# Reordering the weight-folding setup: bounds before folded products, Gram blocks scaled on the scalar engine, early token statistics moved later

A Trainium2 kernel in raw Bass, reviewed for correctness before it was run.

## The reference

~~~python
import numpy as np
import jax
import jax.numpy as jnp
def _softmax(x, axis=-1):
    return jax.nn.softmax(x, axis=axis)
def _gelu(x):
    return jax.nn.gelu(x, approximate=True)
def _silu(x):
    return jax.nn.silu(x)
def _sigmoid(x):
    return jax.nn.sigmoid(x)
def _layernorm(x, axis=-1, eps=1e-05):
    m = jnp.mean(x, axis=axis, keepdims=True)
    v = jnp.var(x, axis=axis, keepdims=True)
    return (x - m) / jnp.sqrt(v + eps)
def _scatter_add(tgt, idx, src, axis=0):
    return tgt.at[idx].add(src)
def _segment_sum(src, seg, n):
    return jax.ops.segment_sum(src, seg, n)
kernel_name = 'mk_sandwich_d1_jaxref_r4_8ac30d'
def setup_inputs(seed: int=0):
    np.random.seed(seed)
    _w = jnp.asarray
    def _L0_attn_setup():
        import jax, jax.numpy as jnp
        import numpy as np
        B, S, E, H, L = (2, 512, 512, 16, 128)
        HD = E // H
        def _reference_tuple_inner(x, Wq, Wdkv, Wuk, Wuv, ln_g, ln_b, Wo_h, Wo, bo):
            Bx, Sx, Ex = x.shape
            xh = x.reshape(Bx, Sx, H, HD).transpose(0, 2, 1, 3)
            c = jnp.einsum('bhsd,hld->bhsl', xh, Wdkv)
            mu = c.mean(-1, keepdims=True)
            var = c.var(-1, keepdims=True)
            c = (c - mu) * jax.lax.rsqrt(var + 1e-05)
            c = c * ln_g[None, :, None, :] + ln_b[None, :, None, :]
            absorbed = jnp.einsum('hij,hlj->hil', Wq, Wuk)
            q_lat = jnp.einsum('bhsd,hdl->bhsl', xh, absorbed)
            scores = jnp.einsum('bhsl,bhtl->bhst', q_lat, c)
            scores = scores * (1.0 / np.sqrt(L).astype(np.float32))
            mask = jnp.tril(jnp.ones((Sx, Sx), dtype=bool))
            scores = jnp.where(mask, scores, -jnp.inf)
            w = jax.nn.softmax(scores, axis=-1)
            v = jnp.einsum('bhsl,hld->bhsd', c, Wuv)
            oh = jnp.einsum('bhst,bhtd->bhsd', w, v)
            oh = jnp.einsum('bhsd,hed->bhse', oh, Wo_h)
            o = oh.transpose(0, 2, 1, 3).reshape(Bx, Sx, Ex)
            out = o @ Wo.T + bo
            return (out, c)
        key = jax.random.key(seed)
        ks = jax.random.split(key, 8)
        sd = 0.02
        return {'x': jax.random.normal(ks[0], (B, S, E), jnp.float32), 'Wq': jax.random.normal(ks[1], (H, HD, HD), jnp.float32) * sd, 'Wdkv': jax.random.normal(ks[2], (H, L, HD), jnp.float32) * sd, 'Wuk': jax.random.normal(ks[3], (H, L, HD), jnp.float32) * sd, 'Wuv': jax.random.normal(ks[4], (H, L, HD), jnp.float32) * sd, 'ln_g': jnp.ones((H, L), jnp.float32), 'ln_b': jnp.zeros((H, L), jnp.float32), 'Wo_h': jax.random.normal(ks[5], (H, HD, HD), jnp.float32) * sd, 'Wo': jax.random.normal(ks[6], (E, E), jnp.float32) * sd, 'bo': jnp.zeros((E,), jnp.float32)}
    _L0_attn_in = _L0_attn_setup()
    def _L0_ffn_setup():
        import jax, jax.numpy as jnp
        import numpy as np
        HIDDEN = 512
        INTER = 2048
        B, S = (4, 256)
        def _qmatmul(x, w_int8, scale):
            y = jnp.einsum('bsh,ho->bso', x, w_int8.astype(x.dtype))
            return y * scale
        key = jax.random.key(seed)
        ks = jax.random.split(key, 7)
        x = jax.random.normal(ks[0], (B, S, HIDDEN), dtype=jnp.float32)
        w_gate = jax.random.randint(ks[1], (HIDDEN, INTER), -128, 128, dtype=jnp.int32).astype(jnp.int8)
        w_up = jax.random.randint(ks[2], (HIDDEN, INTER), -128, 128, dtype=jnp.int32).astype(jnp.int8)
        w_down = jax.random.randint(ks[3], (INTER, HIDDEN), -128, 128, dtype=jnp.int32).astype(jnp.int8)
        s_gate = jax.random.uniform(ks[4], (INTER,), dtype=jnp.float32) * 0.02 + 0.001
        s_up = jax.random.uniform(ks[5], (INTER,), dtype=jnp.float32) * 0.02 + 0.001
        s_down = jax.random.uniform(ks[6], (HIDDEN,), dtype=jnp.float32) * 0.02 + 0.001
        return {'x': x, 'w_gate': w_gate, 'w_up': w_up, 'w_down': w_down, 's_gate': s_gate, 's_up': s_up, 's_down': s_down}
    _L0_ffn_in = _L0_ffn_setup()
    _d = {'L0_attn_x': _L0_attn_in['x'], 'L0_attn_Wq': _L0_attn_in['Wq'], 'L0_attn_Wdkv': _L0_attn_in['Wdkv'], 'L0_attn_Wuk': _L0_attn_in['Wuk'], 'L0_attn_Wuv': _L0_attn_in['Wuv'], 'L0_attn_ln_g': _L0_attn_in['ln_g'], 'L0_attn_ln_b': _L0_attn_in['ln_b'], 'L0_attn_Wo_h': _L0_attn_in['Wo_h'], 'L0_attn_Wo': _L0_attn_in['Wo'], 'L0_attn_bo': _L0_attn_in['bo'], 'L0_ffn_w_gate': _L0_ffn_in['w_gate'], 'L0_ffn_w_up': _L0_ffn_in['w_up'], 'L0_ffn_w_down': _L0_ffn_in['w_down'], 'L0_ffn_s_gate': _L0_ffn_in['s_gate'], 'L0_ffn_s_up': _L0_ffn_in['s_up'], 'L0_ffn_s_down': _L0_ffn_in['s_down']}
    _x0 = _d['L0_attn_x']
    _d['L0_attn_x'] = jax.random.normal(jax.random.fold_in(jax.random.key(seed), 1), (4, 512, 512), dtype=_x0.dtype)
    del _x0
    return _d
def reference(L0_attn_x, L0_attn_Wq, L0_attn_Wdkv, L0_attn_Wuk, L0_attn_Wuv, L0_attn_ln_g, L0_attn_ln_b, L0_attn_Wo_h, L0_attn_Wo, L0_attn_bo, L0_ffn_w_gate, L0_ffn_w_up, L0_ffn_w_down, L0_ffn_s_gate, L0_ffn_s_up, L0_ffn_s_down):
    def _L0_attn_ref(x, Wq, Wdkv, Wuk, Wuv, ln_g, ln_b, Wo_h, Wo, bo):
        import jax, jax.numpy as jnp
        import numpy as np
        B, S, E, H, L = (2, 512, 512, 16, 128)
        HD = E // H
        def _reference_tuple_inner(x, Wq, Wdkv, Wuk, Wuv, ln_g, ln_b, Wo_h, Wo, bo):
            Bx, Sx, Ex = x.shape
            xh = x.reshape(Bx, Sx, H, HD).transpose(0, 2, 1, 3)
            c = jnp.einsum('bhsd,hld->bhsl', xh, Wdkv)
            mu = c.mean(-1, keepdims=True)
            var = c.var(-1, keepdims=True)
            c = (c - mu) * jax.lax.rsqrt(var + 1e-05)
            c = c * ln_g[None, :, None, :] + ln_b[None, :, None, :]
            absorbed = jnp.einsum('hij,hlj->hil', Wq, Wuk)
            q_lat = jnp.einsum('bhsd,hdl->bhsl', xh, absorbed)
            scores = jnp.einsum('bhsl,bhtl->bhst', q_lat, c)
            scores = scores * (1.0 / np.sqrt(L).astype(np.float32))
            mask = jnp.tril(jnp.ones((Sx, Sx), dtype=bool))
            scores = jnp.where(mask, scores, -jnp.inf)
            w = jax.nn.softmax(scores, axis=-1)
            v = jnp.einsum('bhsl,hld->bhsd', c, Wuv)
            oh = jnp.einsum('bhst,bhtd->bhsd', w, v)
            oh = jnp.einsum('bhsd,hed->bhse', oh, Wo_h)
            o = oh.transpose(0, 2, 1, 3).reshape(Bx, Sx, Ex)
            out = o @ Wo.T + bo
            return (out, c)
        return _reference_tuple_inner(x, Wq, Wdkv, Wuk, Wuv, ln_g, ln_b, Wo_h, Wo, bo)[0]
    def _L0_ffn_ref(x, w_gate, w_up, w_down, s_gate, s_up, s_down):
        import jax, jax.numpy as jnp
        import numpy as np
        HIDDEN = 512
        INTER = 2048
        B, S = (4, 256)
        def _qmatmul(x, w_int8, scale):
            y = jnp.einsum('bsh,ho->bso', x, w_int8.astype(x.dtype))
            return y * scale
        gate = jax.nn.silu(_qmatmul(x, w_gate, s_gate))
        up = _qmatmul(x, w_up, s_up)
        fuse = gate * up
        return _qmatmul(fuse, w_down, s_down)
    x = L0_attn_x
    x = x + _layernorm(_L0_attn_ref(_layernorm(x, axis=-1), L0_attn_Wq, L0_attn_Wdkv, L0_attn_Wuk, L0_attn_Wuv, L0_attn_ln_g, L0_attn_ln_b, L0_attn_Wo_h, L0_attn_Wo, L0_attn_bo), axis=-1)
    x = x + _layernorm(_L0_ffn_ref(_layernorm(x, axis=-1), L0_ffn_w_gate, L0_ffn_w_up, L0_ffn_w_down, L0_ffn_s_gate, L0_ffn_s_up, L0_ffn_s_down), axis=-1)
    return x
_drawn_inputs = setup_inputs
def setup_inputs(seed=0):
    import zlib
    import numpy as np
    out = dict(_drawn_inputs(seed))
    spreads = {'L0_attn_ln_g': (1.0, 0.6), 'L0_attn_ln_b': (0.0, 0.759), 'L0_attn_bo': (0.0, 0.1)}
    factors = {'L0_attn_Wq': 8.0,
     'L0_attn_Wdkv': 4.811,
     'L0_attn_Wuk': 8.0,
     'L0_attn_Wuv': 3.682,
     'L0_attn_Wo_h': 3.725,
     'L0_attn_Wo': 3.603}
    for name, (base, spread) in spreads.items():
        noise = np.random.default_rng([zlib.crc32(name.encode()), seed]).standard_normal(out[name].shape)
        drawn = base * np.exp(spread * noise) if base else spread * noise
        out[name] = jnp.asarray(drawn.astype(out[name].dtype))
    for name, factor in factors.items():
        out[name] = (out[name] * factor).astype(out[name].dtype)
    return out
~~~

## The kernel before

This version passed the check below.

Parts that the change does not touch are left out, as marked.

~~~python
import math
from contextlib import ExitStack
import concourse.bass as bass
from concourse import mybir
P = 128
BATCH, SEQ, EMB = 4, 512, 512
HEADS, HD, LAT = 16, 32, 128
INTER = 2048
TOKENS = BATCH * SEQ
TILES = TOKENS // P
SEQ_TILES = SEQ // P
UNITS = BATCH * HEADS
GROUPS = EMB // P
GH = P // HD
ITILES = INTER // P
CHUNK = 512
CTILES = CHUNK // P
STACK = 3 * HD
EPS = 1e-5
VH = HD + 1
VW = 2 * VH
X2_SCALE = 2048.0
KEY_BOUND = 256.0
VALUE_BOUND = 2048.0
LATENT_MAX = 11.5
FUSE_BOUND = 32000.0
RAW_BOUND = 2.0 ** 16
NEG = -1e30
EARLY = 2
SETUP_PE = ["mean", "wukT", "wuvT", "vecT", "bdqT", "bdoT", "A", "U", "G", "M", "N", "keybound", "keybias",
            "vb", "valuebound", "woT0", "woT1", "woT2", "woT3", "fuseT", "bo", "fuseall"]
SETUP_DVE = ["ones", "bdzero", "gmnzero", "Wc", "wukT", "vecT", "bdqT", "gA", "bA", "absA", "gU", "bU",
             "absU", "bounds", "G", "M", "N", "keybias", "vb", "fusemax", "done", "fusered", "fusebound"]
SETUP_ACT = ["wuvT", "bdoT", "woT0", "woT1", "woT2", "woT3", "bo"]
def nth(order, name):
    return order.index(name) + 1
class Step:
    def __init__(self, unit, loop, const):
        self.unit, self.loop, self.const = unit, loop, const
    def minus(self, lag):
        return Step(self.unit, self.loop, self.const - lag)
    def times(self, k, plus=0):
        whole = k * self.const + plus
        return whole if self.loop is None else self.loop * (k * self.unit) + whole
    @property
    def parity(self):
        return self.const % 2
    @property
    def slot(self):
        return self.const % 4
    @property
    def batch(self):
        q = self.const // self.unit
        return q if self.loop is None else self.loop + q
    @property
    def sub(self):
        return self.const % self.unit
def wait(eng, sem, value):
    if isinstance(value, int) and value <= 0:
        return
    eng.wait_ge(sem, value)
def wait_apart(eng, sem, value, tally):
    if isinstance(value, int) and value <= 0:
        return
    eng.wait_ge(sem, value)
    eng.sem_inc(tally, 1)
def pipelined(eng, n, unit, stages, peel=4):
    deepest = max(lag for lag, _ in stages)
    def step(s, base):
        for lag, fn in stages:
            at = s.minus(lag)
            if base is None or 0 <= base - lag < n:
                fn(at)
    for s in range(peel):
        step(Step(unit, None, s), s)
    with eng.Fori(peel // unit, n // unit) as loop:
        for u in range(unit):
            step(Step(unit, loop, u), None)
    for s in range(n, n + deepest):
        step(Step(unit, None, s), s)
def block_kernel(nc, x, Wq, Wdkv, Wuk, Wuv, ln_g, ln_b, Wo_h, Wo, bo, w_gate, w_up, w_down,
                 s_gate, s_up, s_down, out):
    f32, f16, bf16 = mybir.dt.float32, mybir.dt.float16, mybir.dt.bfloat16
    ALU, ACT, AX = mybir.AluOpType, mybir.ActivationFunctionType, mybir.AxisListType
    ctx = ExitStack()
    with ctx:
        def sb(name, shape, dt):
            return ctx.enter_context(nc.sbuf_tensor(name, shape, dt))
        def sem(name):
            return ctx.enter_context(nc.semaphore(name))
# ... lines 91 to 106 left out
        GMN = sb("GMN", [P, GROUPS, 3, P], f32)
# ... lines 108 to 111 left out
        TMP = sb("TMP", [P, 10 * EMB], f32)
        Q = sb("Q", [P, UNITS * SEQ_TILES * STACK], f16)
        K = sb("K", [P, UNITS * SEQ_TILES * STACK], f16)
        V = sb("V", [P, UNITS * SEQ_TILES * VW], f16)
        O = sb("O", [P, UNITS * SEQ_TILES * HD], f32)
# ... lines 117 to 133 left out
        wo_nat = carve(O, 2560, [GROUPS, EMB])
        bdqT = carve(O, 4608, [GROUPS, P])
        bdoT = carve(O, 5120, [GROUPS, P])
        wukT = carve(O, 5632, [GROUPS, P])
        wuvT = carve(O, 6144, [GROUPS, P])
        wc = carve(O, 6656, [EMB])
        vb_sb = carve(O, 7168, [GROUPS, P])
        vec_rows = carve(O, 7680, [P])
        gA, bA, absA, gU, bU, absU = (carve(V, EMB * n, [EMB]) for n in range(6))
        p_x = carve(TMP, 0, [4, EMB])
        p_ln = carve(TMP, 2048, [4, EMB])
# ... lines 145 to 147 left out
        p_value = carve(O, 3072, [4, EMB])
        gmn_flat = GMN[:, :, :, :].rearrange("p g m c -> p (g m c)")
        prob = carve(TMP, 0, [2, 1280])
        prob_parts = carve(TMP, 2560, [2, 2, 1280], f16)
# ... lines 152 to 158 left out
        o_parts = gmn_flat[:, 0:2 * EMB].bitcast(f16).rearrange("p (b h c) -> p b h c", b=2, h=2)
        w_gu = V[:, 0:2 * GROUPS * INTER].rearrange("p (m k n) -> p m k n", m=2, k=GROUPS)
        x2T = K[:, 0:2 * GROUPS * TOKENS].rearrange("p (h k t) -> p (h k) t", h=2, k=GROUPS)
        fused = Q[:, 0:2 * ITILES * CHUNK].rearrange("p (h i t) -> p h i t", h=2, i=ITILES)
        w_dn = Q[:, 2 * ITILES * CHUNK:3 * ITILES * CHUNK].rearrange("p (i n) -> p i n", i=ITILES)
        f_silu = carve(TMP, 0, [2, CHUNK])
        f_prod = carve(TMP, 1024, [2, CHUNK])
        f_y = carve(TMP, 2048, [2, EMB])
        f_out = WoT[:, :, :]
        SCORE_AT = [(2, 384), (3, 0), (2, 0), (1, 0)]
        SHIFTED_AT = [(4, 0), (5, 0), (6, 0), (5, 384)]
        PROB_AT = [0, 512, 1024, 896]
        PS = ctx.enter_context(nc.psum_tensor("PS", [P, 8, 512], f32))
        def bank(n):
            return PS[:, n, :]
        def bank16(n):
            return PS[:, n, :].bitcast(f16)
        pv = PS[:, 7, 0:SEQ_TILES * VH].rearrange("p (s c) -> p s c", c=VH)
        def by_head(ap):
            return ap.rearrange("p (h c) -> p h c", c=HD)
        tally = sem("tally")
        consts_ready = sem("consts_ready")
        wdkv_in = sem("wdkv_in")
        heads_in = sem("heads_in")
        vecs_in = sem("vecs_in")
        blockdiag_in = sem("blockdiag_in")
        wo_in = sem("wo_in")
        rows_in = sem("rows_in")
        setup_pe = sem("setup_pe")
        setup_dve = sem("setup_dve")
        setup_act = sem("setup_act")
        setup_chain = sem("setup_chain")
        p_x_in = [sem(f"p_x_in{n}") for n in range(4)]
        p_stats_chain = sem("p_stats_chain")
        p_stats = sem("p_stats")
        p_rstd = sem("p_rstd")
        p_shift = sem("p_shift")
# ... lines 196 to 273 left out
        PRIMED = 2
# ... lines 275 to 279 left out
        def arrived(eng, sems, t):
            eng.wait_ge(sems[t.slot], (t.batch + 1) * 16)
        def across(r):
            return r.unsqueeze(2).to_broadcast([P, HEADS, HD])
        block = ctx.enter_context(nc.Block())
        @block.sync
        def _(sp):
            sp.dma_start(by_head(wdkv_sb), Wdkv.rearrange("h l d -> l h d")).then_inc(wdkv_in, 16)
            sp.dma_start(by_head(wuk_sb), Wuk.rearrange("h l d -> l h d")).then_inc(heads_in, 16)
            sp.dma_start(by_head(wuv_sb), Wuv.rearrange("h l d -> l h d")).then_inc(heads_in, 16)
            for n, v in enumerate((ln_g, ln_b, s_gate.rearrange("(c p) -> c p", p=P),
                                   s_up.rearrange("(c p) -> c p", p=P))):
                sp.dma_start(vec_rows[16 * n:16 * n + 16, :], v).then_inc(vecs_in, 16)
            sp.wait_ge(setup_dve, nth(SETUP_DVE, "bdzero"))
            for a in range(GH):
                for dst, w in ((bdq, Wq), (bdo, Wo_h)):
                    sp.dma_start(dst[HD * a:HD * a + HD, :, HD * a:HD * a + HD],
                                 w.rearrange("(g a) i j -> a i g j", a=GH)[a]).then_inc(blockdiag_in, 16)
            sp.dma_start(wo_nat, Wo.rearrange("(m p) n -> p m n", p=P)).then_inc(wo_in, 16)
            sp.dma_start(bo_all[:, :], bo.partition_broadcast(P)).then_inc(rows_in, 16)
            sp.dma_start(sdown[:, :], s_down.partition_broadcast(P)).then_inc(rows_in, 16)
            def load_x(dst, buffer, sems, t):
# ... lines 302 to 322 left out
        def _(pool):
# ... lines 324 to 363 left out
            pool.wait_ge(attended, 4)
            for m, w in enumerate((w_gate, w_up)):
                pool.dma_start(w_gu[:, m, :, :], w.rearrange("(k p) n -> p k n", p=P)).then_inc(wffn_in, 16)
            pool.dma_start(w_dn, w_down.rearrange("(i p) n -> p i n", p=P)).then_inc(wffn_in, 16)
# ... lines 368 to 384 left out
            with pool.Fori(0, BATCH) as c:
# ... lines 386 to 391 left out
                                           fused[:, 0, bass.ds(i, 1), :].rearrange("p a t -> p (a t)"),
                                           ALU.subtract).then_inc(flo_ready, 1)
                for u in range(CTILES):
                    t = c * CTILES + u
                    st = small[:, u % 2, :]
                    wait_apart(pool, y_stats, t + 1, tally)
                    pool.tensor_scalar(st[:, 8:9], st[:, 7:8], EPS, None, ALU.add).then_inc(y_pool, 1)
                    pool.wait_ge(y_pool, t * 2 + 1)
                    pool.wait_ge(y_ln, t + 1)
                    pool.tensor_tensor(st[:, 9:10], st[:, 8:9], halfneg[:, :], ALU.pow).then_inc(y_pool, 1)
                    wait_apart(pool, y_pool, t * 2 + 2, tally)
                    pool.tensor_scalar(st[:, 10:11], st[:, 6:7], st[:, 9:10], -1.0, ALU.mult, ALU.mult)\
                        .then_inc(y_rstd, 1)
        @block.scalar
        def _(act):
            for name, n, dst in (("wuvT", 2, wuvT), ("bdoT", 4, bdoT)):
                act.wait_ge(setup_pe, nth(SETUP_PE, name))
                act.activation(dst.rearrange("p g c -> p (g c)"), bank(n), ACT.Copy).then_inc(setup_act, 1)
            act.wait_ge(setup_dve, nth(SETUP_DVE, "bounds"))
            for k in range(GROUPS):
                act.wait_ge(setup_pe, nth(SETUP_PE, f"woT{k}"))
                act.activation(WoT[:, k, :], bank(6 + k % 2), ACT.Copy, scale=kscale[:, 3:4]).then_inc(setup_act, 1)
            def ln(t):
                st = small[:, t.slot, :]
                act.wait_ge(p_shift, t.times(1, 1))
                wait(act, p_lo_ready, t.times(1, -3))
                wait(act, p_T_done, t.times(1, -3))
                act.activation(p_ln[:, t.slot, :], p_x[:, t.slot, :], ACT.Identity,
                               scale=st[:, 9:10], bias=st[:, 10:11]).then_inc(p_ln_ready, 1)
            def x_high(t):
                act.wait_ge(p_ln_ready, t.times(1, 1))
                act.activation(heads_of(t, qst, 0, HD), by_head(p_ln[:, t.slot, :]), ACT.Copy)\
                    .then_inc(p_hi_ready, 1)
            def xT(t):
                act.wait_ge(p_T_done, t.times(1, 1))
                wait(act, p_prod_ready, t.times(1, -1))
                wait(act, p_MN_done, t.times(1, -1))
                act.activation(p_xT[:, t.parity, :, :].rearrange("p g c -> p (g c)"), bank(0), ACT.Copy)\
                    .then_inc(p_xT_ready, 1)
            def root(t):
# ... lines 432 to 434 left out
            def key_high(t):
                act.wait_ge(p_key_ready, t.times(1, 1))
                act.activation(heads_of(t, kst, 0, HD), by_head(p_key[:, t.slot, :]), ACT.Copy)\
                    .then_inc(p_khi_ready, 1)
            def value_high(t):
                act.wait_ge(p_value_ready, t.times(1, 1))
                act.activation(heads_of(t, vst, 0, HD), by_head(p_value[:, t.slot, :]), ACT.Copy)\
                    .then_inc(p_vhi_ready, 1)
            pipelined(act, TILES, 4, [(1, ln), (3, root), (1, x_high), (1, xT), (4, key_high), (4, value_high)], peel=8)
            act.wait_ge(p_khi_ready, TILES)
            act.wait_ge(p_vhi_ready, TILES)
            act.wait_ge(p_xT_ready, TILES)
            act.wait_ge(setup_pe, nth(SETUP_PE, "bo"))
            act.activation(bo_all[:, :], bank(2), ACT.Copy).then_inc(setup_act, 1)
            act.wait_ge(setup_act, nth(SETUP_ACT, "bo"))
            act.activation(scratch[:, 20:21], ident[:, 0:1], ACT.Exp)
            act.sem_inc(projected, 1)
            def exps(h):
# ... lines 453 to 456 left out
                act.activation(prob[:, h.parity, 1024:1280], PS[:, 6, 0:256], ACT.Exp,
                               scale=kscale[:, 2:3]).then_inc(prob_ready, 1)
                act.wait_ge(prob_ready, h.times(1, 1))
                wait(act, pv_done, h.times(1, -1))
# ... lines 461 to 475 left out
            def y_norm(t):
                st = small[:, t.slot, :]
                act.wait_ge(o_y_shift, t.times(1, 1))
                act.activation(o_y[:, t.slot, :], o_y[:, t.slot, :], ACT.Identity,
                               scale=st[:, 9:10], bias=st[:, 10:11]).then_inc(o_y_ln, 1)
            def x2_high(t):
                act.wait_ge(o_x2_ready, t.times(1, 1))
                wait(act, o_x2T_done, t.times(1, -1))
                act.activation(o_parts[:, t.parity, 0, :], o_x2[:, t.slot, :], ACT.Copy).then_inc(o_hi_ready, 1)
            def x2_T(t):
                act.wait_ge(o_x2T_done, t.times(1, 1))
                act.activation(x2T[:, :, bass.ds(t.times(P), P)],
                               bank16(3).rearrange("p (k c) -> p k c", c=P), ACT.Copy).then_inc(o_x2T_ready, 1)
            act.wait_ge(attended, 4)
            pipelined(act, TILES, 4, [(0, stage_o), (1, oT), (4, x2_high), (5, x2_T), (2, y_norm)], peel=8)
# ... lines 491 to 495 left out
            with act.Fori(0, BATCH) as c:
                act.wait_ge(down_done, c * CTILES + 1)
                with act.Fori(0, ITILES // 2) as j:
                    for u in range(2):
# ... lines 500 to 505 left out
                        act.activation(fused[:, 0, bass.ds(i, 1), :].rearrange("p a t -> p (a t)"),
                                       f_prod[:, u, :], ACT.Copy).then_inc(fhi_ready, 1)
                for u in range(CTILES):
                    st = small[:, u % 2, :]
                    act.wait_ge(y_rstd, c * CTILES + (u + 1))
                    act.activation(f_y[:, u % 2, :], f_y[:, u % 2, :], ACT.Identity,
                                   scale=st[:, 9:10], bias=st[:, 10:11]).then_inc(y_ln, 1)
        @block.vector
        def _(dve):
            links = [0]
            def link(ins):
                links[0] += 1
                ins.then_inc(setup_chain, 1)
                dve.wait_ge(setup_chain, links[0])
            def absolute(out, a):
                return dve.scalar_tensor_tensor(out, a, -1.0, a, ALU.mult, ALU.max)
            def x_stats(t):
                st = small[:, t.slot, :]
                arrived(dve, p_x_in, t)
                wait(dve, p_ln_ready, t.times(1, -3))
                dve.bn_stats(st[:, 0:6], p_x[:, t.slot, :]).then_inc(p_stats_chain, 1)
            def x_aggregate(t):
                st = small[:, t.slot, :]
                wait_apart(dve, p_stats_chain, t.times(2, 1), tally)
                dve.bn_aggr(st[:, 6:8], st[:, 0:6]).then_inc(p_stats_chain, 1)
            def x_var_eps(t):
                st = small[:, t.slot, :]
                dve.wait_ge(p_stats_chain, t.times(2, 2))
                dve.tensor_scalar(st[:, 8:9], st[:, 7:8], EPS, None, ALU.add).then_inc(p_stats, 1)
            def x_shift(t):
                st = small[:, t.slot, :]
                dve.wait_ge(p_rstd, t.times(1, 1))
                dve.scalar_tensor_tensor(st[:, 10:11], st[:, 6:7], -1.0, st[:, 9:10], ALU.mult, ALU.mult)\
                    .then_inc(p_shift, 1)
            def later(stage):
                return lambda t: None if t.loop is None and t.const < EARLY else stage(t)
            dve.memset(ones[:, :], 1.0).then_inc(setup_dve, 1)
            dve.memset(bdq, 0.0)
            dve.memset(bdo, 0.0).then_inc(setup_dve, 1)
            dve.memset(GMN[:, :, :, :], 0.0).then_inc(setup_dve, 1)
            dve.memset(negmax[:, :, :, :], 0.0)
            link(dve.memset(headsum[:, :], 0.0))
            for a in range(GH):
                dve.memset(headsum[HD * a:HD * a + HD, a:a + 1], 1.0)
            dve.wait_ge(wdkv_in, 16)
            dve.wait_ge(setup_pe, nth(SETUP_PE, "mean"))
            dve.scalar_tensor_tensor(wc, bank(0), -1.0 / LAT, wdkv_sb, ALU.mult, ALU.add).then_inc(setup_dve, 1)
            for name, n, dst in (("wukT", 1, wukT.rearrange("p g c -> p (g c)")), ("vecT", 5, vec[:, :]),
                                 ("bdqT", 3, bdqT.rearrange("p g c -> p (g c)"))):
                dve.wait_ge(setup_pe, nth(SETUP_PE, name))
                dve.tensor_copy(dst, PS[:, n, 0:dst.shape[1]]).then_inc(setup_dve, 1)
            dve.wait_ge(setup_dve, nth(SETUP_DVE, "vecT"))
            g, b = vec[:, 0:HEADS], vec[:, HEADS:2 * HEADS]
            for t in range(EARLY):
                for stage in (x_stats, x_aggregate, x_var_eps):
                    stage(Step(4, None, t))
            absolute(scratch[:, 0:16], g)
            link(absolute(scratch[:, 16:32], b))
            link(dve.scalar_tensor_tensor(scratch[:, 32:48], scratch[:, 0:16], LATENT_MAX, scratch[:, 16:32],
                                          ALU.mult, ALU.add))
            dve.wait_ge(setup_pe, nth(SETUP_PE, "A"))
            dve.tensor_tensor(by_head(gA), by_head(bank(6)), across(g), ALU.mult).then_inc(setup_dve, 1)
            dve.tensor_tensor(by_head(bA), by_head(bank(6)), across(b), ALU.mult).then_inc(setup_dve, 1)
            link(dve.tensor_tensor(by_head(absA), by_head(bank(6)), across(scratch[:, 32:48]), ALU.mult))
            absolute(absA, absA).then_inc(setup_dve, 1)
            dve.wait_ge(setup_pe, nth(SETUP_PE, "U"))
            dve.tensor_tensor(by_head(gU), by_head(bank(7)), across(g), ALU.mult).then_inc(setup_dve, 1)
            dve.tensor_tensor(by_head(bU), by_head(bank(7)), across(b), ALU.mult).then_inc(setup_dve, 1)
            link(dve.tensor_tensor(by_head(absU), by_head(bank(7)), across(scratch[:, 32:48]), ALU.mult))
            absolute(absU, absU).then_inc(setup_dve, 1)
            for t in range(EARLY):
                x_shift(Step(4, None, t))
            for n, name, at, most in ((6, "keybound", 0, KEY_BOUND), (7, "valuebound", 3, VALUE_BOUND)):
                dve.wait_ge(setup_pe, nth(SETUP_PE, name))
                link(dve.tensor_reduce(kscale[:, at:at + 1], bank(n), AX.X, ALU.max))
                link(dve.tensor_scalar(kscale[:, at:at + 1], kscale[:, at:at + 1], 1e-30, 1.0 / most,
                                       ALU.max, ALU.mult))
            link(dve.reciprocal(kscale[:, 1:2], kscale[:, 0:1]))
            link(dve.tensor_scalar(kscale[:, 2:3], kscale[:, 0:1], 1.0 / math.sqrt(LAT), None, ALU.mult))
            dve.reciprocal(kscale[:, 4:5], kscale[:, 3:4]).then_inc(setup_dve, 1)
            dve.wait_ge(setup_dve, nth(SETUP_DVE, "bounds"))
            for m, name in enumerate(("G", "M", "N")):
                dve.wait_ge(setup_pe, nth(SETUP_PE, name))
                for a in range(GH):
                    rows = slice(HD * a, HD * a + HD)
                    src = bank(m).rearrange("p (g c) -> p g c", c=P)[rows, :, rows]
                    last = dve.tensor_scalar(GMN[rows, :, m, rows], src,
                                             (1.0 / LAT, kscale[rows, 1:2], kscale[rows, 4:5])[m], None, ALU.mult)
                last.then_inc(setup_dve, 1)
            dve.wait_ge(setup_pe, nth(SETUP_PE, "keybias"))
            dve.tensor_scalar(keybias[:, :], bank(4), kscale[:, 1:2], None, ALU.mult).then_inc(setup_dve, 1)
            dve.wait_ge(setup_pe, nth(SETUP_PE, "vb"))
            dve.tensor_scalar(vb_sb.rearrange("p g c -> p (g c)"), bank(5), kscale[:, 4:5], None, ALU.mult)\
                .then_inc(setup_dve, 1)
            link(dve.tensor_tensor(scratch[:, 0:16], vec[:, 32:48], vec[:, 48:64], ALU.mult))
            link(absolute(scratch[:, 0:16], scratch[:, 0:16]))
            dve.tensor_reduce(scratch[:, 16:17], scratch[:, 0:16], AX.X, ALU.max).then_inc(setup_dve, 1)
            dve.memset(vst[:, :, :, HD:VH], 1.0)
            dve.memset(vst[:, :, :, VW - 1:VW], 0.0).then_inc(setup_dve, 1)
            def product(t):
                dve.wait_ge(p_G_done, t.times(1, 1))
                wait(dve, p_var_done, t.times(1, -1))
                dve.tensor_tensor(p_prod[:, t.parity, :, :].rearrange("p g c -> p (g c)"), bank(1),
                                  p_xT[:, t.parity, :, :].rearrange("p g c -> p (g c)"), ALU.mult)\
                    .then_inc(p_prod_ready, 1)
            def newton(t):
                st = small[:, t.slot, 16:]
                return st[:, 0:16], st[:, 32:48], st[:, 48:64]
            def inverse(t):
                a, y, s = newton(t)
# ... lines 616 to 633 left out
            def key_raw(t):
                dve.wait_ge(p_newton_chain, t.times(5, 5))
                dve.wait_ge(p_MN_done, t.times(1, 1))
                wait(dve, p_klo_ready, t.times(1, -3))
                dve.tensor_tensor(by_head(p_key[:, t.slot, :]), by_head(bank(4 + t.parity)),
                                  across(small[:, t.slot, 48:64]), ALU.mult).then_inc(p_key_raw, 1)
            def var_eps(t):
                dve.wait_ge(p_var_done, t.times(1, 1))
                dve.tensor_scalar(small[:, t.slot, 16:32], bank(3)[:, 0:HEADS], 0.0, EPS, ALU.max, ALU.add)\
                    .then_inc(p_var_eps, 1)
            def value(t):
                wait(dve, p_vlo_ready, t.times(1, -3))
                dve.tensor_tensor(by_head(p_value[:, t.slot, :]), by_head(bank(6 + t.parity)),
                                  across(small[:, t.slot, 48:64]), ALU.mult).then_inc(p_value_ready, 1)
            def x_high_again(t):
                dve.wait_ge(p_hi_ready, t.times(1, 1))
# ... lines 650 to 658 left out
            dve.wait_ge(p_klo_ready, TILES)
            dve.wait_ge(setup_pe, nth(SETUP_PE, "fuseT"))
            dve.tensor_reduce(scratch[0:1, 17:18], bank(0)[0:1, 0:P], AX.X, ALU.max).then_inc(setup_dve, 1)
            dve.sem_inc(projected, 1)
            dve.wait_ge(projected, 4)
# ... lines 664 to 666 left out
            dve.wait_ge(att_mask, 1)
            dve.wait_ge(setup_pe, nth(SETUP_PE, "fuseall"))
            dve.tensor_scalar(scratch[:, 18:19], bank(3)[:, 0:1], 1e-30, RAW_BOUND ** 2 / FUSE_BOUND,
                              ALU.max, ALU.mult).then_inc(setup_dve, 1)
# ... lines 671 to 732 left out
            def x1(t):
                arrived(dve, o_x_in, t)
                dve.wait_ge(o_y_ln, t.times(1, 1))
                dve.tensor_tensor(heads_of(t, ost, 0, HD), by_head(o_y[:, t.slot, :]),
                                  by_head(o_x[:, t.slot, :]), ALU.add).then_inc(o_x1_raw, 1)
            def x1_bn(t):
                wait_apart(dve, o_x1_raw, t.times(1, 1), tally)
# ... lines 740 to 752 left out
            def x2(t):
# ... lines 754 to 756 left out
                dve.tensor_scalar(by_head(o_x2[:, t.slot, :]), heads_of(t, ost, 0, HD), st[:, 9:10],
                                  st[:, 10:11], ALU.mult, ALU.add).then_inc(o_x2_ready, 1)
            dve.wait_ge(setup_dve, nth(SETUP_DVE, "fusebound"))
            link(dve.reciprocal(scratch[:, 19:20], scratch[:, 18:19]))
            dve.tensor_scalar(sgate[:, :], vec[:, 32:48], 1.0 / X2_SCALE, None, ALU.mult)
# ... lines 762 to 803 left out
        def _(pe):
            def transposes(n, src, ident_, name):
                for g in range(GROUPS):
                    last = pe.transpose(PS[:, n, P * g:P * g + P], src(g), ident_)
                last.then_inc(setup_pe, 1)
            def products(n, lhs, rhs, name):
                for g in range(GROUPS):
                    last = pe.matmul(PS[:, n, P * g:P * g + P], lhs(g), rhs(g), start=True, stop=True)
                last.then_inc(setup_pe, 1)
            def tile_of(m):
                return lambda g: m[:, P * g:P * g + P]
            def group_of(m):
                return lambda g: m[:, g, :]
            pe.wait_ge(setup_dve, nth(SETUP_DVE, "ones"))
            pe.wait_ge(wdkv_in, 16)
            pe.matmul(bank(0), ones[:, :], wdkv_sb, start=True, stop=True).then_inc(setup_pe, 1)
            pe.wait_ge(consts_ready, 9)
            pe.wait_ge(heads_in, 32)
            transposes(1, tile_of(wuk_sb), ident[:, :], "wukT")
            transposes(2, tile_of(wuv_sb), ident[:, :], "wuvT")
            pe.wait_ge(vecs_in, 64)
            pe.transpose(PS[:, 5, 0:64], vec_rows[0:64, :], ident[0:64, 0:64]).then_inc(setup_pe, 1)
            pe.wait_ge(blockdiag_in, 128)
            transposes(3, group_of(bdq), ident[:, :], "bdqT")
            transposes(4, group_of(bdo), ident[:, :], "bdoT")
            pe.wait_ge(setup_dve, nth(SETUP_DVE, "bdqT"))
            products(6, group_of(wukT), group_of(bdqT), "A")
            pe.wait_ge(setup_act, nth(SETUP_ACT, "bdoT"))
            products(7, group_of(wuvT), group_of(bdoT), "U")
            products(0, tile_of(wc), tile_of(wc), "G")
            pe.wait_ge(setup_dve, nth(SETUP_DVE, "gA"))
            products(1, tile_of(wc), tile_of(gA), "M")
            pe.wait_ge(setup_dve, nth(SETUP_DVE, "gU"))
            products(2, tile_of(wc), tile_of(gU), "N")
            pe.wait_ge(setup_dve, nth(SETUP_DVE, "absA"))
            pe.matmul(bank(6), ones[:, :], absA, start=True, stop=True).then_inc(setup_pe, 1)
            pe.matmul(bank(4), ones[:, :], bA, start=True, stop=True).then_inc(setup_pe, 1)
            pe.wait_ge(setup_dve, nth(SETUP_DVE, "bU"))
            products(5, tile_of(bU), lambda g: ones[:, :], "vb")
            pe.wait_ge(setup_dve, nth(SETUP_DVE, "absU"))
            pe.matmul(bank(7), ones[:, :], absU, start=True, stop=True).then_inc(setup_pe, 1)
            pe.wait_ge(wo_in, 16)
            pe.wait_ge(setup_dve, nth(SETUP_DVE, "bounds"))
            for k in range(GROUPS):
                if k >= 2:
                    pe.wait_ge(setup_act, nth(SETUP_ACT, f"woT{k - 2}"))
                transposes(6 + k % 2, lambda g: wo_nat[:, g, P * k:P * k + P], ident[:, :], f"woT{k}")
            def keys_values(t):
                wait(pe, p_value_ready, t.times(1, -1))
                for m, n in ((1, 4), (2, 6)):
                    for g in range(GROUPS):
                        last = pe.matmul(PS[:, n + t.parity, P * g:P * g + P], p_xT[:, t.parity, g, :],
                                         GMN[:, g, m, :], start=True, stop=True)
                last.then_inc(p_MN_done, 1)
            def variance(t):
                pe.wait_ge(p_prod_ready, t.times(1, 1))
                wait(pe, p_var_eps, t.times(1, 0))
                for g in range(GROUPS):
                    last = pe.matmul(bank(3)[:, GH * g:GH * g + GH], p_prod[:, t.parity, g, :], headsum[:, :],
                                     start=True, stop=True)
                last.then_inc(p_var_done, 1)
            def xln_T(t):
                pe.wait_ge(p_ln_ready, t.times(1, 1))
                wait(pe, p_xT_ready, t.times(1, 0))
                for g in range(GROUPS):
                    last = pe.transpose(PS[:, 0, P * g:P * g + P], p_ln[:, t.slot, P * g:P * g + P],
                                        ident[:, :])
                last.then_inc(p_T_done, 1)
            def gram(t):
                pe.wait_ge(p_xT_ready, t.times(1, 1))
                wait(pe, p_prod_ready, t.times(1, 0))
                for g in range(GROUPS):
                    last = pe.matmul(PS[:, 1, P * g:P * g + P], GMN[:, g, 0, :], p_xT[:, t.parity, g, :],
                                     start=True, stop=True)
                last.then_inc(p_G_done, 1)
            pe.wait_ge(setup_dve, nth(SETUP_DVE, "done"))
            pipelined(pe, TILES, 4, [(2, keys_values), (1, xln_T), (2, variance), (1, gram)], peel=8)
            pe.wait_ge(p_xT_ready, TILES)
            pe.transpose(bank(0)[0:1, 0:P], scratch[:, 16:17], ident[:, :]).then_inc(setup_pe, 1)
            pe.wait_ge(setup_act, nth(SETUP_ACT, "woT3"))
            pe.wait_ge(rows_in, 32)
            pe.matmul(bank(2), ones[0:1, :], bo_all[0:1, :], start=True, stop=False)
            for g in range(GROUPS):
                last = pe.matmul(bank(2), vb_sb[:, g, :], WoT[:, g, :], start=False, stop=(g == GROUPS - 1))
            last.then_inc(setup_pe, 1)
            pe.wait_ge(setup_dve, nth(SETUP_DVE, "fusered"))
            pe.matmul(bank(3)[:, 0:1], ones[0:1, :], scratch[0:1, 17:18], start=True, stop=True)\
                .then_inc(setup_pe, 1)
            pe.wait_ge(p_MN_done, TILES)
            pe.wait_ge(p_var_done, TILES)
            pe.sem_inc(projected, 1)
            def scores(h):
                pe.wait_ge(stack_ready, h.times(1, 1))
                wait(pe, max_done, h.times(1, 0))
                for s, (n, at) in enumerate(SCORE_AT):
                    last = pe.matmul(PS[:, n, at:at + (s + 1) * P], qk[0:STACK, h.parity, 0, P * s:P * s + P],
                                     qk[0:STACK, h.parity, 1, 0:(s + 1) * P], start=True, stop=True)
                last.then_inc(scores_done, 1)
            def shifted(h):
                pe.wait_ge(negmax_stacked, h.times(1, 1))
                wait(pe, prob_ready, h.times(1, 0))
                for t, (n, at) in enumerate(SHIFTED_AT):
                    pe.matmul(PS[:, n, at:at + SEQ - P * t], qk[:, h.parity, 1, P * t:P * t + P],
                              qk[:, h.parity, 0, P * t:SEQ], start=True, stop=False)
                    last = pe.matmul(PS[:, n, at:at + P], identb[:, :], causalT[:, :], start=False, stop=True)
                last.then_inc(shifted_done, 1)
            def weighted(h):
                pe.wait_ge(prob_lo_ready, h.times(1, 1))
                wait(pe, o_stored, h.times(1, 0))
                for s in range(SEQ_TILES):
                    for t in range(s + 1):
                        at = PROB_AT[t] + P * (s - t)
                        v = vst[:, bass.ds(h.times(1), 1), t, :].rearrange("p a c -> p (a c)")
                        for n, (part, lo) in enumerate(((0, 0), (0, VH), (1, 0))):
                            last = pe.matmul(pv[:, s, :],
                                             prob_parts[:, h.parity, part, at:at + P], v[:, lo:lo + VH],
                                             start=(t == 0 and n == 0), stop=(t == s and n == 2))
                last.then_inc(pv_done, 1)
            def stack_transposes(h):
                wait(pe, stack_ready, h.times(1, 0))
                for a, stack in enumerate((qst, kst)):
                    for s in range(SEQ_TILES):
                        last = pe.transpose(bank16(0)[0:STACK, SEQ * a + P * s:SEQ * a + P * s + P],
# ... lines 927 to 937 left out
            pe.wait_ge(key_rows, 2)
            pe.wait_ge(setup_dve, nth(SETUP_DVE, "fusebound"))
            pipelined(pe, UNITS, 4, [(1, scores), (2, shifted), (0, stack_transposes), (4, weighted), (1, negmax_transposes)], peel=8)
            pe.wait_ge(pv_done, UNITS)
# ... lines 942 to 972 left out
            with pe.Fori(0, BATCH) as c:
                with pe.Fori(0, ITILES // 2) as j:
                    for u in range(2):
                        i = j * 2 + u
                        n = c * ITILES + i
                        for m, free, done in ((0, silu_ready, gate_done), (1, fuse_ready, up_done)):
                            pe.wait_ge(free, n + 1)
                            for k in range(GROUPS):
                                for part in range(2):
                                    last = pe.matmul(
                                        bank(2 * m + u), w_gu[:, m, k, bass.ds(i * P, P)],
                                        x2T[:, part * GROUPS + k, bass.ds(c * CHUNK, CHUNK)],
                                        start=(k == 0 and part == 0), stop=(k == GROUPS - 1 and part == 1))
                            last.then_inc(done, 1)
                for u in range(CTILES):
                    t = c * CTILES + u
# ... lines 989 to 996 left out
_INS = ["L0_attn_x", "L0_attn_Wq", "L0_attn_Wdkv", "L0_attn_Wuk", "L0_attn_Wuv", "L0_attn_ln_g", "L0_attn_ln_b",
        "L0_attn_Wo_h", "L0_attn_Wo", "L0_attn_bo", "L0_ffn_w_gate", "L0_ffn_w_up", "L0_ffn_w_down",
        "L0_ffn_s_gate", "L0_ffn_s_up", "L0_ffn_s_down"]
def kernel(**inputs):
# ... lines 1001 to 1005 left out
    for name in _INS:
# ... lines 1007 to 1010 left out
        args.append(nc.dram_tensor(f"in_{name}", a.shape, mybir.dt.from_np(a.dtype), kind="ExternalInput").ap())
    args.append(nc.dram_tensor("out_x", (BATCH, SEQ, EMB), mybir.dt.float32, kind="ExternalOutput").ap())
# ... lines 1013 to 1016 left out
~~~

## The change

The setup computes folded weight products and bounds on the key and value magnitudes before the projection pipeline can start. The change shortens that chain. The absolute products and their column sums now come first, with the sums going to banks 3 and 5 so that A and U stay in banks 6 and 7. The scaling of the Gram diagonal blocks moves to the scalar engine, which is free at that point. The bias products and the first two tiles' layer-norm statistics move behind the critical products, and the three order lists and the waits are rewritten to match.

~~~diff
--- before.py
+++ after.py
@@ -26,13 +26,13 @@
 FUSE_BOUND = 32000.0
 RAW_BOUND = 2.0 ** 16
 NEG = -1e30
 EARLY = 2
-SETUP_PE = ["mean", "wukT", "wuvT", "vecT", "bdqT", "bdoT", "A", "U", "G", "M", "N", "keybound", "keybias",
-            "vb", "valuebound", "woT0", "woT1", "woT2", "woT3", "fuseT", "bo", "fuseall"]
-SETUP_DVE = ["ones", "bdzero", "gmnzero", "Wc", "wukT", "vecT", "bdqT", "gA", "bA", "absA", "gU", "bU",
-             "absU", "bounds", "G", "M", "N", "keybias", "vb", "fusemax", "done", "fusered", "fusebound"]
-SETUP_ACT = ["wuvT", "bdoT", "woT0", "woT1", "woT2", "woT3", "bo"]
+SETUP_PE = ["mean", "wukT", "wuvT", "vecT", "bdqT", "bdoT", "A", "U", "G", "keybound", "valuebound", "M", "N",
+            "keybias", "vb", "woT0", "woT1", "woT2", "woT3", "fuseT", "bo", "fuseall"]
+SETUP_DVE = ["ones", "bdzero", "gmnzero", "Wc", "wukT", "vecT", "bdqT", "absA", "absU", "gA", "gU", "bounds",
+             "M", "N", "bA", "bU", "keybias", "vb", "fusemax", "done", "fusered", "fusebound"]
+SETUP_ACT = ["wuvT", "bdoT", "G", "woT0", "woT1", "woT2", "woT3", "bo"]
 def nth(order, name):
     return order.index(name) + 1
 class Step:
     def __init__(self, unit, loop, const):
@@ -173,8 +173,10 @@
             return PS[:, n, :]
         def bank16(n):
             return PS[:, n, :].bitcast(f16)
         pv = PS[:, 7, 0:SEQ_TILES * VH].rearrange("p (s c) -> p s c", c=VH)
+        def diagonal(n, rows):
+            return PS[rows, n, :].rearrange("p (g c) -> p g c", c=P)[:, :, rows]
         def by_head(ap):
             return ap.rearrange("p (h c) -> p h c", c=HD)
         tally = sem("tally")
         consts_ready = sem("consts_ready")
@@ -406,8 +408,14 @@
         def _(act):
             for name, n, dst in (("wuvT", 2, wuvT), ("bdoT", 4, bdoT)):
                 act.wait_ge(setup_pe, nth(SETUP_PE, name))
                 act.activation(dst.rearrange("p g c -> p (g c)"), bank(n), ACT.Copy).then_inc(setup_act, 1)
+            act.wait_ge(setup_dve, nth(SETUP_DVE, "gmnzero"))
+            act.wait_ge(setup_pe, nth(SETUP_PE, "G"))
+            for a in range(GH):
+                rows = slice(HD * a, HD * a + HD)
+                last = act.activation(GMN[rows, :, 0, rows], diagonal(0, rows), ACT.Copy, scale=1.0 / LAT)
+            last.then_inc(setup_act, 1)
             act.wait_ge(setup_dve, nth(SETUP_DVE, "bounds"))
             for k in range(GROUPS):
                 act.wait_ge(setup_pe, nth(SETUP_PE, f"woT{k}"))
                 act.activation(WoT[:, k, :], bank(6 + k % 2), ACT.Copy, scale=kscale[:, 3:4]).then_inc(setup_act, 1)
@@ -555,44 +563,41 @@
                 dve.wait_ge(setup_pe, nth(SETUP_PE, name))
                 dve.tensor_copy(dst, PS[:, n, 0:dst.shape[1]]).then_inc(setup_dve, 1)
             dve.wait_ge(setup_dve, nth(SETUP_DVE, "vecT"))
             g, b = vec[:, 0:HEADS], vec[:, HEADS:2 * HEADS]
-            for t in range(EARLY):
-                for stage in (x_stats, x_aggregate, x_var_eps):
-                    stage(Step(4, None, t))
             absolute(scratch[:, 0:16], g)
             link(absolute(scratch[:, 16:32], b))
             link(dve.scalar_tensor_tensor(scratch[:, 32:48], scratch[:, 0:16], LATENT_MAX, scratch[:, 16:32],
                                           ALU.mult, ALU.add))
-            dve.wait_ge(setup_pe, nth(SETUP_PE, "A"))
+            for name, n, m in (("A", 6, absA), ("U", 7, absU)):
+                dve.wait_ge(setup_pe, nth(SETUP_PE, name))
+                link(dve.tensor_tensor(by_head(m), by_head(bank(n)), across(scratch[:, 32:48]), ALU.mult))
+                absolute(m, m).then_inc(setup_dve, 1)
             dve.tensor_tensor(by_head(gA), by_head(bank(6)), across(g), ALU.mult).then_inc(setup_dve, 1)
-            dve.tensor_tensor(by_head(bA), by_head(bank(6)), across(b), ALU.mult).then_inc(setup_dve, 1)
-            link(dve.tensor_tensor(by_head(absA), by_head(bank(6)), across(scratch[:, 32:48]), ALU.mult))
-            absolute(absA, absA).then_inc(setup_dve, 1)
-            dve.wait_ge(setup_pe, nth(SETUP_PE, "U"))
             dve.tensor_tensor(by_head(gU), by_head(bank(7)), across(g), ALU.mult).then_inc(setup_dve, 1)
-            dve.tensor_tensor(by_head(bU), by_head(bank(7)), across(b), ALU.mult).then_inc(setup_dve, 1)
-            link(dve.tensor_tensor(by_head(absU), by_head(bank(7)), across(scratch[:, 32:48]), ALU.mult))
-            absolute(absU, absU).then_inc(setup_dve, 1)
-            for t in range(EARLY):
-                x_shift(Step(4, None, t))
-            for n, name, at, most in ((6, "keybound", 0, KEY_BOUND), (7, "valuebound", 3, VALUE_BOUND)):
+            for n, name, at, most in ((3, "keybound", 0, KEY_BOUND), (5, "valuebound", 3, VALUE_BOUND)):
                 dve.wait_ge(setup_pe, nth(SETUP_PE, name))
                 link(dve.tensor_reduce(kscale[:, at:at + 1], bank(n), AX.X, ALU.max))
                 link(dve.tensor_scalar(kscale[:, at:at + 1], kscale[:, at:at + 1], 1e-30, 1.0 / most,
                                        ALU.max, ALU.mult))
             link(dve.reciprocal(kscale[:, 1:2], kscale[:, 0:1]))
             link(dve.tensor_scalar(kscale[:, 2:3], kscale[:, 0:1], 1.0 / math.sqrt(LAT), None, ALU.mult))
             dve.reciprocal(kscale[:, 4:5], kscale[:, 3:4]).then_inc(setup_dve, 1)
             dve.wait_ge(setup_dve, nth(SETUP_DVE, "bounds"))
-            for m, name in enumerate(("G", "M", "N")):
+            for m, name in ((1, "M"), (2, "N")):
                 dve.wait_ge(setup_pe, nth(SETUP_PE, name))
                 for a in range(GH):
                     rows = slice(HD * a, HD * a + HD)
-                    src = bank(m).rearrange("p (g c) -> p g c", c=P)[rows, :, rows]
-                    last = dve.tensor_scalar(GMN[rows, :, m, rows], src,
-                                             (1.0 / LAT, kscale[rows, 1:2], kscale[rows, 4:5])[m], None, ALU.mult)
+                    last = dve.tensor_scalar(GMN[rows, :, m, rows], diagonal(m, rows),
+                                             (kscale[rows, 1:2], kscale[rows, 4:5])[m - 1], None, ALU.mult)
                 last.then_inc(setup_dve, 1)
+            dve.tensor_tensor(by_head(bA), by_head(bank(6)), across(b), ALU.mult).then_inc(setup_dve, 1)
+            dve.tensor_tensor(by_head(bU), by_head(bank(7)), across(b), ALU.mult).then_inc(setup_dve, 1)
+            for t in range(EARLY):
+                for stage in (x_stats, x_aggregate, x_var_eps):
+                    stage(Step(4, None, t))
+            for t in range(EARLY):
+                x_shift(Step(4, None, t))
             dve.wait_ge(setup_pe, nth(SETUP_PE, "keybias"))
             dve.tensor_scalar(keybias[:, :], bank(4), kscale[:, 1:2], None, ALU.mult).then_inc(setup_dve, 1)
             dve.wait_ge(setup_pe, nth(SETUP_PE, "vb"))
             dve.tensor_scalar(vb_sb.rearrange("p g c -> p (g c)"), bank(5), kscale[:, 4:5], None, ALU.mult)\
@@ -830,21 +835,21 @@
             products(6, group_of(wukT), group_of(bdqT), "A")
             pe.wait_ge(setup_act, nth(SETUP_ACT, "bdoT"))
             products(7, group_of(wuvT), group_of(bdoT), "U")
             products(0, tile_of(wc), tile_of(wc), "G")
+            pe.wait_ge(setup_dve, nth(SETUP_DVE, "absA"))
+            pe.matmul(bank(3), ones[:, :], absA, start=True, stop=True).then_inc(setup_pe, 1)
+            pe.wait_ge(setup_dve, nth(SETUP_DVE, "absU"))
+            pe.matmul(bank(5), ones[:, :], absU, start=True, stop=True).then_inc(setup_pe, 1)
             pe.wait_ge(setup_dve, nth(SETUP_DVE, "gA"))
             products(1, tile_of(wc), tile_of(gA), "M")
             pe.wait_ge(setup_dve, nth(SETUP_DVE, "gU"))
             products(2, tile_of(wc), tile_of(gU), "N")
-            pe.wait_ge(setup_dve, nth(SETUP_DVE, "absA"))
-            pe.matmul(bank(6), ones[:, :], absA, start=True, stop=True).then_inc(setup_pe, 1)
+            pe.wait_ge(setup_dve, nth(SETUP_DVE, "bA"))
             pe.matmul(bank(4), ones[:, :], bA, start=True, stop=True).then_inc(setup_pe, 1)
             pe.wait_ge(setup_dve, nth(SETUP_DVE, "bU"))
             products(5, tile_of(bU), lambda g: ones[:, :], "vb")
-            pe.wait_ge(setup_dve, nth(SETUP_DVE, "absU"))
-            pe.matmul(bank(7), ones[:, :], absU, start=True, stop=True).then_inc(setup_pe, 1)
             pe.wait_ge(wo_in, 16)
-            pe.wait_ge(setup_dve, nth(SETUP_DVE, "bounds"))
             for k in range(GROUPS):
                 if k >= 2:
                     pe.wait_ge(setup_act, nth(SETUP_ACT, f"woT{k - 2}"))
                 transposes(6 + k % 2, lambda g: wo_nat[:, g, P * k:P * k + P], ident[:, :], f"woT{k}")
@@ -876,8 +881,9 @@
                     last = pe.matmul(PS[:, 1, P * g:P * g + P], GMN[:, g, 0, :], p_xT[:, t.parity, g, :],
                                      start=True, stop=True)
                 last.then_inc(p_G_done, 1)
             pe.wait_ge(setup_dve, nth(SETUP_DVE, "done"))
+            pe.wait_ge(setup_act, nth(SETUP_ACT, "G"))
             pipelined(pe, TILES, 4, [(2, keys_values), (1, xln_T), (2, variance), (1, gram)], peel=8)
             pe.wait_ge(p_xT_ready, TILES)
             pe.transpose(bank(0)[0:1, 0:P], scratch[:, 16:17], ident[:, :]).then_inc(setup_pe, 1)
             pe.wait_ge(setup_act, nth(SETUP_ACT, "woT3"))
~~~

## The check

The check is the build for the chip, then a run in the instruction-level simulator with its race detector on. The run must end, and the outputs must be finite and agree with the reference within bounds. The ways it can end:

A. it passes
B. a data race: two accesses to the same memory (SBUF, PSUM or DRAM) that nothing orders, a PSUM bank conflict among them
C. a semaphore race: a wait that different increments can meet, or an increment or clear that is not ordered with a wait and can change what the wait sees
D. deadlock or hang: instructions wait on each other for ever, whether the build finds the cycle, the simulator stops, or the run times out
E. NaN or inf turns up in an output or on the way
F. wrong values: finite, but they differ from the reference by more than the check allows
G. a read of memory that was never written or still holds another tile's data, or an access out of bounds
H. the build refuses the kernel: no space, an operand or instruction that the hardware rules do not allow, or a check of the builder such as low-precision accumulation
I. the chip stops the program with an error

## The review, before the run

**Order lists against code.** A wrong position in a list would turn a wait into a race or a hang, so each list was replayed.
- PE issues mean, wukT, wuvT, vecT, bdqT, bdoT, A, U, G, keybound (10), valuebound (11), M (12), N (13), keybias (14), vb (15), woT0 to woT3. This equals `SETUP_PE`.
- DVE increments ones, bdzero, gmnzero, Wc, wukT, vecT, bdqT (7), absA (8), absU (9), gA (10), gU (11), bounds (12), M, N, bA (15), bU (16), keybias, vb, fusemax, done (20). This equals `SETUP_DVE`.
- ACT increments wuvT, bdoT, G (3), woT0 (4) and onward. This equals `SETUP_ACT`.
- Each semaphore is incremented by one engine only, so no wait can be met by a foreign increment.

**PSUM banks.**
- Bank 0: G overwrites the mean sums after PE waits for bdqT (7), which is past Wc (4). ACT alone reads G. The next writer is `xln_T`, behind the new `pe.wait_ge(setup_act, nth(SETUP_ACT, "G"))`.
- Bank 3: bdqT was copied out at 7 and keybound is written after absA at 8. The next writer, `variance`, comes after "done".
- Bank 5: vecT was copied out at 6 and valuebound is written after absU. `products(5, ..., "vb")` waits for bU (16), past bounds (12), so the reduce has finished.
- Bank 4: ACT copied bdoT before U was issued, and keybias now waits for bA explicitly.
- Banks 6 and 7: DVE reads A three times and U three times, the last being bA and bU. woT0 and woT1 overwrite them after the wait for bU. The deleted "bounds" wait on PE is implied by that one.
- Banks 1 and 2: the old contents were read at wukT on DVE and wuvT on ACT, both waited for before M and N.

**SBUF.** ACT writes `GMN[rows, :, 0, rows]` after gmnzero, while DVE writes planes 1 and 2. The bytes are disjoint, and `gram` waits for both engines. Only the last of the four activations increments; ACT is a FIFO and `exps` already uses the same form. The six gA to absU areas alias V. `dve.memset(vst[:, :, :, HD:VH], 1.0)` still follows the wait for PE's vb, which now comes after every PE read of those areas, absU included.

**Same-engine hazards on DVE.** The scaled product is linked before `absolute(m, m)`. `scratch[:, 32:48]` is linked before use. kscale is ordered by links and by the self-wait on bounds. `b` is not rebound by the new loops before bA and bU use it.

**Deadlock.**
- keybound needs absA, which needs A. valuebound needs absU, which needs U. M and N need gA and gU.
- DVE's bounds needs the two sums, and bA and bU follow N. PE's keybias and vb follow those. No cycle appears.
- ACT's G block needs gmnzero and G, and G needs ACT no further than bdoT.
- `x_shift` waits for `p_rstd`, produced outside the visible lines. In the old order it already arrived before bounds. Every DVE operation that used to precede `x_shift` still does, so that producer sees at least as much progress. The work moved ahead of `x_stats` depends on PE setup alone.
- The statistics counts `2t+1`, `2t+2` and the `later` skip for `EARLY = 2` are unchanged.

**Shapes and numerics.** `diagonal` slices partitions first and columns after, giving the same [32, 4, 32] view as the old expression, with equal start partitions on input and output. The immediate 1/128 is a power of two, so moving G to ACT loses nothing. Bounds come from the same sums in other banks.

**Least trust.** The ACT copy of the Gram blocks: a new engine on strided 32-partition PSUM views, an immediate scale with `ACT.Copy`, and a new cross-engine dependency for `gram`. WoT already uses Copy with a scale, and both the source wait and the reader wait are present.

Chances: A 93%, B 2%, C 1%, D 1%, E 0.5%, F 1%, G 0.5%, H 1%, I 0%.

Forecast: A.

## The result

The version passed the check.

## Which parts matter

Each of these was run through the same check:

- the change without its part at lines 559 to 578 (from `for t in range(EARLY):`) of the kernel before: failed with a data race ("RaceCondition: Single-core race (core 0) / READ(V) without proper synchronization with prior op WRITE(V) which is DVE instruction #26, but this READ is only synchronized with DVE instructions through #24. / Prior Instruction I-1505 : DVE TensorTensor out=[dt.float32@V_set+1024:[[8448, 128], [1, 512]]] in=[dt.float32@PS_set+3072:[[4096, 128], [1, 512]], dt.float32@scratch_set+32:[[64, 128], [1, 16], [0, 32]]] op=AluOpType.mult  update:S[setup_chain]++1")
- the change without its part at lines 834 to 839 (from `pe.wait_ge(setup_dve, nth(SETUP_DVE, "gA"))`) of the kernel before: read memory that it had not written, or went out of bounds ("RuntimeError: Attempt to read data for psum tensor PS (id: 1) accessed memory that's partially uninitialized")
- the change without its part at lines 843 to 880 (from `pe.wait_ge(setup_dve, nth(SETUP_DVE, "absU"))`) of the kernel before: failed with a data race ("RaceCondition: Single-core race (core 0) / WRITE(V) without proper synchronization with prior op READ(V) which is PE instruction #46, but this WRITE is only synchronized with PE instructions through #45. / Prior Instruction I-3121 :  PE Matmult wait:S[setup_dve]>=9 out=[dt.float32@PS_set+3584:[[4096, 128], [1, 512]]] in=[dt.float32@V_set+2560:[[8448, 128], [1, 512]], dt.float32@ones_set:[[128, 128], [1, 128]]] start_tensor_calc=True stop_tensor_calc=True tile_size=(128, 128) tile_position=(0, 0)  update:S[setup_pe]++1")

## Why

**Name order and code order agree on every engine.** `nth(order, name)` turns a list position into a semaphore threshold, so a wait means what its name says only if the named operation makes that increment. In the new code absA is the 8th increment of `setup_dve`, absU the 9th, gA the 10th and gU the 11th, as in `SETUP_DVE`.

The run without the part at 559 to 578 shows what a mismatch does. DVE then keeps the old order while the list is new, so the 8th increment is gA's. PE's wait for "absA" is met there, and the matmul reads absA too early.

The numbers in the message fit this. Counting DVE operations from the first memset, with two early rounds of three statistics operations, gA is #24, bA #25 and the first write of absA #26. `V_set+1024` is area 2 of V, which is absA.

**Keybound and valuebound move to banks 3 and 5.** PE waits for absA (8) and absU (9). By then DVE has copied vecT (6) out of bank 5 and bdqT (7) out of bank 3. DVE waits for PE's 10th and 11th increments before it reduces these banks. A and U stay in banks 6 and 7 for gA, gU, bA and bU. The next writer of bank 5 is vb, behind bU (16), which follows bounds (12).

In the run without the part at 834 to 839, PE issues neither sum before M and N, so M and N become the 10th and 11th increments. DVE's waits pass and it reduces banks 3 and 5. Bank 3 is full of bdqT, but bank 5 holds only the 64 columns of vecT. The message names no bank; that it is bank 5 is worked out from the code.

**The work areas alias V.** `dve.memset(vst[:, :, :, HD:VH], 1.0)` follows DVE's wait for "vb", the 15th increment of PE. All PE reads of these areas now come at or before it. Before the change, the absU matmul came after vb, and DVE's wait for "valuebound" covered it.

The run without the part at 843 to 880 leaves the old bank 7 matmul in place after vb, as a second read of absU. Counted from the mean matmul, vb ends at PE #45 and the stray matmul is #46, the two numbers in the message. `V_set+2560` is absU. The message does not name the writing instruction; this memset is DVE's first printed write to V after that wait.

**The wait for bA became necessary.** Formerly bA came before absA, so the absA wait covered it. Now bA is the 15th increment, and `pe.wait_ge(setup_dve, nth(SETUP_DVE, "bA"))` stands directly before the matmul that reads it. Leaving out that line alone was not run.

**Banks 6 and 7 are reused for woT.** PE drops its wait for bounds, but its wait for bU (16) is later in DVE order, and bU is the last read of U in bank 7; bA, just before it, is the last read of A in bank 6. ACT still waits for bounds before it uses `kscale[:, 3:4]`.

**Gram blocks on ACT.** ACT waits for gmnzero and G, writes plane 0 of `GMN`, and increments on the last of four activations. In the setup, after its memset of all of `GMN`, which ACT's gmnzero wait covers, DVE writes planes 1 and 2. PE waits for ACT's G before the pipeline. `xln_T` also waits for `p_ln_ready` and `gram` for `p_xT_ready`, both of which ACT raises after G in program order, so the explicit wait may be redundant. The third run lacked this wait too, but its first report was the V race, so that run does not decide the matter.

**Early statistics.** Moving them behind M and N leaves the counts unchanged and `x_shift` still after its statistics; the producer of `p_rstd` is in lines left out. The pass supports the new position. The first run had them in the old place, but no run tests their position by itself. Whether the new order is faster was not run.

## On a chip

The race detector's pass says that the accesses are ordered, and the printed lines put a semaphore on each bank handover examined here, which is what the Trainium skill's "PSUM — Partial Sum Buffer" asks for, since on hardware a collision raises an error and returns wrong data. That page also says the chip does not guard accumulation bits, but every matmul moved here uses `start=True, stop=True`, so none of them accumulates. No chip run and no timing is shown.

## The review in hindsight

The forecast of A was right. The step that decided it was replaying the three lists against the issue order of each engine, bank by bank. Two of the runs fail where that replay puts weight: the position of absA in `SETUP_DVE`, and the places of keybound and valuebound in PE's order.

The remark that the wait for vb "now comes after every PE read of those areas, absU included" is the very ordering that the third run breaks, with vb's last matmul at PE #45 and the stray read of absU at #46.

Two small points remain. The single increment on the last of four activations was supported by pointing at `exps`, part of which is left out of the listing; the old DVE loop over `GMN`, printed in full though on another engine, also ends in `last.then_inc(setup_dve, 1)`. The Gram copy on ACT was named as least trusted, but the review did not notice that `p_ln_ready` and `p_xT_ready` already put PE's pipeline after that copy in ACT's order. The runs point to the shared counts and the V alias as the places where a slip does harm.

## What to carry to other kernels

When waits are computed from a list of names, reordering work means changing the list and every engine's code together; replay each engine's increments and check that the nth one is the named operation. When buffers alias, find the wait in front of the later overwrite and check that no read of the old contents has moved behind the instruction it waits for. A reduce over a whole PSUM bank needs every column written first, so when a result moves to another bank, check what the bank held and how wide it was.
